# SBUF layout: a spacer tensor ahead of the feed-forward working buffers that reuse the attention phase's memory

A Trainium2 kernel in raw Bass, reviewed for correctness before it was run.

## The reference

~~~python
import numpy as np
import jax
import jax.numpy as jnp
def _softmax(x, axis=-1):
    return jax.nn.softmax(x, axis=axis)
def _gelu(x):
    return jax.nn.gelu(x, approximate=True)
def _silu(x):
    return jax.nn.silu(x)
def _sigmoid(x):
    return jax.nn.sigmoid(x)
def _layernorm(x, axis=-1, eps=1e-05):
    m = jnp.mean(x, axis=axis, keepdims=True)
    v = jnp.var(x, axis=axis, keepdims=True)
    return (x - m) / jnp.sqrt(v + eps)
def _scatter_add(tgt, idx, src, axis=0):
    return tgt.at[idx].add(src)
def _segment_sum(src, seg, n):
    return jax.ops.segment_sum(src, seg, n)
kernel_name = 'mk_seq_preln_d1_jaxref_r4_123956'
def setup_inputs(seed: int=0):
    np.random.seed(seed)
    _w = jnp.asarray
    def _L0_attn_setup():
        import jax, jax.numpy as jnp
        import numpy as np
        B, S, D, H = (4, 1024, 256, 16)
        DH = D // H
        key = jax.random.key(seed)
        ks = jax.random.split(key, 6)
        std = 0.02
        return {'hidden_states': jax.random.normal(ks[0], (B, S, D), jnp.float32), 'Wq': jax.random.normal(ks[1], (D, D), jnp.float32) * std, 'bq': jnp.zeros((D,), jnp.float32), 'Wqa': jax.random.normal(ks[2], (D, H), jnp.float32) * std, 'bqa': jnp.zeros((H,), jnp.float32), 'Wk': jax.random.normal(ks[3], (D, D), jnp.float32) * std, 'bk': jnp.zeros((D,), jnp.float32), 'Wka': jax.random.normal(ks[4], (D, H), jnp.float32) * std, 'bka': jnp.zeros((H,), jnp.float32), 'Wt': jax.random.normal(ks[5], (D, D), jnp.float32) * std, 'bt': jnp.zeros((D,), jnp.float32)}
    _L0_attn_in = _L0_attn_setup()
    def _L0_ffn_setup():
        import jax, jax.numpy as jnp
        import numpy as np
        D, H, O, E, TOPK = (256, 1024, 256, 8, 2)
        B, S = (4, 256)
        key = jax.random.key(seed)
        ks = jax.random.split(key, 12)
        std = 0.02
        return {'hidden_states': jax.random.normal(ks[0], (B, S, D), dtype=jnp.float32), 'norm_weight': jnp.ones((D,), dtype=jnp.float32), 'router_w': jax.random.normal(ks[1], (E, D), dtype=jnp.float32) * std, 'sw1': jax.random.normal(ks[2], (D, H), dtype=jnp.float32) * (1.0 / np.sqrt(D)), 'sb1': jnp.zeros((H,), dtype=jnp.float32), 'sw2': jax.random.normal(ks[3], (H, O), dtype=jnp.float32) * (1.0 / np.sqrt(H)), 'sb2': jnp.zeros((O,), dtype=jnp.float32), 'ew1': jax.random.normal(ks[4], (E, D, H), dtype=jnp.float32) * (1.0 / np.sqrt(D)), 'eb1': jnp.zeros((E, H), dtype=jnp.float32), 'ew2': jax.random.normal(ks[5], (E, H, O), dtype=jnp.float32) * (1.0 / np.sqrt(H)), 'eb2': jnp.zeros((E, O), dtype=jnp.float32)}
    _L0_ffn_in = _L0_ffn_setup()
    _d = {'L0_attn_hidden_states': _L0_attn_in['hidden_states'], 'L0_attn_Wq': _L0_attn_in['Wq'], 'L0_attn_bq': _L0_attn_in['bq'], 'L0_attn_Wqa': _L0_attn_in['Wqa'], 'L0_attn_bqa': _L0_attn_in['bqa'], 'L0_attn_Wk': _L0_attn_in['Wk'], 'L0_attn_bk': _L0_attn_in['bk'], 'L0_attn_Wka': _L0_attn_in['Wka'], 'L0_attn_bka': _L0_attn_in['bka'], 'L0_attn_Wt': _L0_attn_in['Wt'], 'L0_attn_bt': _L0_attn_in['bt'], 'L0_ffn_norm_weight': _L0_ffn_in['norm_weight'], 'L0_ffn_router_w': _L0_ffn_in['router_w'], 'L0_ffn_sw1': _L0_ffn_in['sw1'], 'L0_ffn_sb1': _L0_ffn_in['sb1'], 'L0_ffn_sw2': _L0_ffn_in['sw2'], 'L0_ffn_sb2': _L0_ffn_in['sb2'], 'L0_ffn_ew1': _L0_ffn_in['ew1'], 'L0_ffn_eb1': _L0_ffn_in['eb1'], 'L0_ffn_ew2': _L0_ffn_in['ew2'], 'L0_ffn_eb2': _L0_ffn_in['eb2']}
    _x0 = _d['L0_attn_hidden_states']
    _d['L0_attn_hidden_states'] = jax.random.normal(jax.random.fold_in(jax.random.key(seed), 1), (2, 2048, 256), dtype=_x0.dtype)
    del _x0
    return _d
def reference(L0_attn_hidden_states, L0_attn_Wq, L0_attn_bq, L0_attn_Wqa, L0_attn_bqa, L0_attn_Wk, L0_attn_bk, L0_attn_Wka, L0_attn_bka, L0_attn_Wt, L0_attn_bt, L0_ffn_norm_weight, L0_ffn_router_w, L0_ffn_sw1, L0_ffn_sb1, L0_ffn_sw2, L0_ffn_sb2, L0_ffn_ew1, L0_ffn_eb1, L0_ffn_ew2, L0_ffn_eb2):
    def _L0_attn_ref(hidden_states, Wq, bq, Wqa, bqa, Wk, bk, Wka, bka, Wt, bt):
        import jax, jax.numpy as jnp
        import numpy as np
        B, S, D, H = (4, 1024, 256, 16)
        DH = D // H
        b, s, dm = hidden_states.shape
        h = bqa.shape[0]
        dh = dm // h
        scale = 1.0 / np.sqrt(dh)
        mixed_q = hidden_states @ Wq + bq
        mixed_k = hidden_states @ Wk + bk
        q_score = (mixed_q @ Wqa + bqa) * scale
        q_w = jax.nn.softmax(q_score, axis=1)
        pooled_q = jnp.einsum('bsh,bshd->bhd', q_w, mixed_q.reshape(b, s, h, dh))
        pooled_q = pooled_q.reshape(b, 1, dm)
        mixed_qk = mixed_k * pooled_q
        k_score = (mixed_qk @ Wka + bka) * scale
        k_w = jax.nn.softmax(k_score, axis=1)
        pooled_k = jnp.einsum('bsh,bshd->bhd', k_w, mixed_qk.reshape(b, s, h, dh))
        wv = pooled_k[:, None, :, :] * mixed_q.reshape(b, s, h, dh)
        wv = wv.reshape(b, s, dm)
        return wv @ Wt + bt + mixed_q
    def _L0_ffn_ref(hidden_states, norm_weight, router_w, sw1, sb1, sw2, sb2, ew1, eb1, ew2, eb2):
        import jax, jax.numpy as jnp
        import numpy as np
        D, H, O, E, TOPK = (256, 1024, 256, 8, 2)
        B, S = (4, 256)
        b, s, d = hidden_states.shape
        var = jnp.mean(jnp.square(hidden_states), axis=-1, keepdims=True)
        normed = hidden_states * jax.lax.rsqrt(var + 1e-08) * norm_weight
        shared = jnp.maximum(normed @ sw1 + sb1, 0.0) @ sw2 + sb2
        flat = normed.reshape(-1, d)
        T = flat.shape[0]
        probs = jax.nn.sigmoid(flat @ router_w.T)
        scores, idx = jax.lax.top_k(probs, TOPK)
        w = scores / (jnp.sum(scores, axis=-1, keepdims=True) + 1e-06)
        comb = jnp.zeros((T, E), dtype=flat.dtype)
        comb = comb.at[jnp.arange(T)[:, None], idx].add(w)
        h = jnp.maximum(jnp.einsum('td,edh->teh', flat, ew1) + eb1[None, :, :], 0.0)
        eo = jnp.einsum('teh,eho->teo', h, ew2) + eb2[None, :, :]
        routed = jnp.einsum('teo,te->to', eo, comb)
        return shared + routed.reshape(b, s, -1)
    x = L0_attn_hidden_states
    x = x + _L0_attn_ref(_layernorm(x, axis=-1), L0_attn_Wq, L0_attn_bq, L0_attn_Wqa, L0_attn_bqa, L0_attn_Wk, L0_attn_bk, L0_attn_Wka, L0_attn_bka, L0_attn_Wt, L0_attn_bt)
    x = x + _L0_ffn_ref(_layernorm(x, axis=-1), L0_ffn_norm_weight, L0_ffn_router_w, L0_ffn_sw1, L0_ffn_sb1, L0_ffn_sw2, L0_ffn_sb2, L0_ffn_ew1, L0_ffn_eb1, L0_ffn_ew2, L0_ffn_eb2)
    return x
_drawn_inputs = setup_inputs
def setup_inputs(seed=0):
    import zlib
    import numpy as np
    out = dict(_drawn_inputs(seed))
    spreads = {'L0_attn_bq': (0.0, 0.1),
     'L0_attn_bqa': (0.0, 2.0),
     'L0_attn_bk': (0.0, 0.624),
     'L0_attn_bka': (0.0, 2.0),
     'L0_attn_bt': (0.0, 0.1),
     'L0_ffn_norm_weight': (1.0, 0.2),
     'L0_ffn_sb1': (0.0, 0.1),
     'L0_ffn_sb2': (0.0, 0.1),
     'L0_ffn_eb1': (0.0, 0.1),
     'L0_ffn_eb2': (0.0, 0.1)}
    factors = {'L0_attn_Wqa': 47.661, 'L0_attn_Wk': 25.165, 'L0_attn_Wka': 33.281, 'L0_attn_Wt': 5.296}
    for name, (base, spread) in spreads.items():
        noise = np.random.default_rng([zlib.crc32(name.encode()), seed]).standard_normal(out[name].shape)
        drawn = base * np.exp(spread * noise) if base else spread * noise
        out[name] = jnp.asarray(drawn.astype(out[name].dtype))
    for name, factor in factors.items():
        out[name] = (out[name] * factor).astype(out[name].dtype)
    return out
~~~

## The kernel before

This version passed the check below.

Parts that the change does not touch are left out, as marked.

~~~python
from contextlib import ExitStack
import numpy as np
import concourse.bass as bass
from concourse import mybir
ALU = mybir.AluOpType
ACT = mybir.ActivationFunctionType
F32 = mybir.dt.float32
F32R = mybir.dt.float32r
BF16 = mybir.dt.bfloat16
I32 = mybir.dt.int32
U32 = mybir.dt.uint32
X = mybir.AxisListType.X
P = 128
D, KD = 256, 2
H, MH = 1024, 8
E = 8
NH = 16
B, S = 2, 2048
T = B * S
NT = T // P
CH = 4
NC = NT // CH
GRP = [(0, 8), (8, 16), (16, 24), (24, 32)]
ZGRP = [(0, 8), (8, 16), (16, 24), (24, 32)]
ROWS = {"S": 4, "A": 4, "B": 2, "C": 1}
PATTERN = "BACABBACABACABBACABACACABAC"
NA, NBT, NCT = (PATTERN.count(k) for k in "ABC")
SLOTS = NA + NBT + NCT
UNITS = 4 * NA + 2 * NBT + NCT
ROW_B, ROW_C, ROW_END = 4 * NA * P, (4 * NA + 2 * NBT) * P, UNITS * P
SH = NT // 4
SA = 5
SZ = SH - SA
FIND = 2
CW = 72
NP = 2 * NT
PAIRS = 8
MAXU = T // P
W2 = KD * H
EPS_LN, EPS_RMS, EPS_W = 1e-5, 1e-8, 1e-6
SCALE = float(D // NH) ** -0.5
C_ID, C_TRI, C_ONE = 0, P, 2 * P
C_EYE = 3 * P
C_HM = C_EYE + KD * D
C_IOTA = C_HM + KD * NH
C_SCAN = C_IOTA + E
C_THR = C_SCAN + E * NT
C_RHO = C_THR + E * MAXU
C_CUM = C_RHO + SLOTS * E
C_LANE = C_CUM + 3 * E
C_TILE = C_LANE + P
C_ROW = C_TILE + NP
C_HILO = C_ROW + 1
C_ALL = C_HILO + 1
A_WQT = 0
A_WQA = KD * D
A_WKA = A_WQA + KD * 32
A_BQ = A_WKA + KD * 32
A_BK = A_BQ + KD
A_RW = A_BK + KD
A_BQA = A_RW + KD * 32
A_BKA = A_BQA + 1
A_WQ = A_BKA + 1
A_WK, A_WT, A_WKT = A_WQ + KD * D, A_WQ + 2 * KD * D, A_WQ + 3 * KD * D
A_ALL = A_WKT + KD * D
def build(nc, x, consts, attn, norm, bt, wpack, b1pack, b2pack, out):
    with ExitStack() as ctx:
        def sb(name, shape, dt=F32):
            return ctx.enter_context(nc.sbuf_tensor(name, shape, dt))
        def ps(name, shape):
            return ctx.enter_context(nc.psum_tensor(name, shape, F32))
        def sem(name):
            return ctx.enter_context(nc.semaphore(name))
        zs = nc.dram_tensor("token_in", [T, D], F32).ap()
        ys = nc.dram_tensor("token_out", [2 * T, D], F32).ap()
        sb("ahead_of_rows", [P, 96])
        x_sb = sb("x_sb", [P, NT, D])
        with ExitStack() as experts:
            w3 = experts.enter_context(nc.sbuf_tensor("w3", [P, 2, W2], F32R))
        with ExitStack() as projection:
            xlow = projection.enter_context(nc.sbuf_tensor("xlow", [P, SH, KD, 512], F32R))
        xT = sb("xT", [P, SH, KD, 512])
        cst = sb("cst", [P, C_ALL])
        nw = sb("nw", [P, KD])
        zscale = sb("zscale", [P, NT])
        dred = sb("dred", [P, B, KD])
        pq = sb("pq", [P, B, KD])
        pk = sb("pk", [P, B, KD])
        small = sb("small", [P, B, 8])
        mrow = sb("mrow", [1, B, 32])
        top = sb("top", [P, 8, NT])
        posm = sb("posm", [P, E, NT])
        sel = posm[:].rearrange("p e t -> p (e t)")[:, 0:P]
        own = posm[:].rearrange("p e t -> p (e t)")[:, P:P + 32]
        dtmp = posm[:].rearrange("p e t -> p (e t)")[:, P + 32:P + 32 + B * KD * NH].rearrange("p (b k h) -> p b k h", b=B, k=KD)
        half = posm[:].rearrange("p e t -> p (e t)")[:, P + 96:P + 104]
        cnt = sb("cnt", [P, 3, E])
        cum = sb("cum", [P, 3, E])
        ends = sb("ends", [P, 3, E])
        offs = sb("offs", [P, 3, E])
        edge = sb("edge", [P, 2, E])
        lift = sb("lift", [P, 2, E])
        half_u, whole_u, over = sb("half_u", [P, E]), sb("whole_u", [P, E]), sb("over", [P, E])
        base = sb("base", [P, 4])
        slots = sb("slots", [P, SLOTS + 2 * NBT + 4 * NCT])
        eid = sb("eid", [P, SLOTS], I32)
        pos = sb("pos", [P, 2, NT], U32)
        dst = sb("dst", [P, CW], U32)
        src = sb("src", [P, CW], U32)
        b1 = sb("b1", [P, 2, MH])
        sb("ahead_of_raw", [P, 40])
        raw = sb("raw", [P, 2, W2])
        with ExitStack() as routing:
            routing.enter_context(nc.sbuf_tensor("two_slots", [P, 2, 2, W2], F32))
            unit_hot = [routing.enter_context(nc.sbuf_tensor(f"unit_hot{i}", [P, PAIRS, CW], BF16)) for i in range(2)]
            value_hot = [routing.enter_context(nc.sbuf_tensor(f"value_hot{i}", [P, PAIRS, 2, CW], BF16)) for i in range(2)]
            ones_hot = routing.enter_context(nc.sbuf_tensor("ones_hot", [P, NT * E], BF16))
            tri_hot = routing.enter_context(nc.sbuf_tensor("tri_hot", [P, 2, P], BF16))
        w = sb("w", [P, 3, 2, W2], F32R)
        whi, wlo = ([pair[:, i, :] for pair in (w[:, 0], w[:, 1], w[:, 2], w3)] for i in range(2))
        xhigh = [w[:, 1 + b].rearrange("p s (i k n) -> p (s i) k n", k=KD, n=512) for b in range(B)]
        b2 = sb("b2", [P, 2, D])
        b2s = sb("b2s", [P, D])
        with ExitStack() as routing:
            lane_hot = routing.enter_context(nc.sbuf_tensor("lane_hot", [P, 2, PAIRS, P], BF16))
        xin = sb("xin", [P, 2, 4, D])
        with ExitStack() as projection:
            projection.enter_context(nc.sbuf_tensor("mixes", [P, B, KD, D], F32))
            mhl = projection.enter_context(nc.sbuf_tensor("mhl", [P, 2, KD, D], F32R))
        fold = sb("fold", [P, 2, B, KD, D])
        gt = fold[:, 0]
        flat = fold[:].rearrange("p a b k d -> p (a b k d)")
        prob = flat[:, 0:B * 512].rearrange("p (b n) -> p b n", b=B)
        route = flat.rearrange("p (r n) -> p r n", r=8)
        pr, pr2, ra, oh1, oh2, oh = (route[:, i, :].rearrange("p (t e) -> p t e", e=E) for i in range(6))
        tot, inc = (route[:, i, :].rearrange("p (e t) -> p e t", e=E) for i in (6, 7))
        thr = route[:, 2, :].rearrange("p (e m) -> p e m", e=E)
        bcmp = flat[:, 0:(SLOTS + NBT + 2 * NCT) * E].rearrange("p (n e) -> p n e", e=E)
        late = flat[:, 4 * NT * E:]
        place = late[:, 0:2 * NP].rearrange("p (s n) -> p s n", s=2)
        part = late[:, 2 * NP:4 * NP].bitcast(U32).rearrange("p (s n) -> p s n", s=2)
        found = late[:, 4 * NP:4 * NP + 3 * CW].rearrange("p (s c) -> p s c", s=3)
        yo = flat[:, 0:4 * D].rearrange("p (r d) -> p r d", r=4)
        with ExitStack() as early:
            z_sb = early.enter_context(nc.sbuf_tensor("z_sb", [P, NT, D], F32))
            att = early.enter_context(nc.sbuf_tensor("att", [P, A_ALL], F32))
            cpair = early.enter_context(nc.sbuf_tensor("cpair", [P, B, D], F32R))
            one2 = early.enter_context(nc.sbuf_tensor("one2", [P, P], F32R))
            stats = early.enter_context(nc.sbuf_tensor("stats", [P, NT, 6], F32))
            ssum, sdif, sm2, mean, var, vare, rstd, nmr = (
                early.enter_context(nc.sbuf_tensor(name, [P, NT], F32))
                for name in ("ssum", "sdif", "sm2", "mean", "var", "vare", "rstd", "nmr"))
            gk = early.enter_context(nc.sbuf_tensor("gk", [P, KD, B, 32], F32))
            pool_sb = early.enter_context(nc.sbuf_tensor("pool_sb", [P, B, KD, NH], F32))
        xhl = sb("xhl", [P, KD, 2, 512], F32R)
        hid = sb("hid", [P, 4, 512])
        hhi = sb("hhi", [P, MH * 512], F32R)
        hlo = sb("hlo", [P, MH * 512], F32R)
        RING = 4
        ring = [xT[:, r].rearrange("p k n -> p (k n)").rearrange("p (k t d) -> p k t d", k=2, t=2) for r in range(RING)]
        psT = ps("psT", [P, 2, 512])
        psU = ps("psU", [P, 4, 512])
        psD = ps("psD", [P, 2, 512])
        ident = cst[:, C_ID:C_ID + P]
        tri = cst[:, C_TRI:C_TRI + P]
        ones = cst[:, C_ONE:C_ONE + P]
        iota = cst[:, C_IOTA:C_IOTA + E].rearrange("p (o e) -> p o e", o=1).to_broadcast([P, NT, E])
        wq = att[:, A_WQ:A_WQ + KD * D].rearrange("p (k n) -> p k n", k=KD)
        wk = att[:, A_WK:A_WK + KD * D].rearrange("p (k n) -> p k n", k=KD)
        wt = att[:, A_WT:A_WT + KD * D].rearrange("p (k n) -> p k n", k=KD)
        wqT = att[:, A_WQT:A_WQT + KD * D].rearrange("p (k n) -> p k n", k=KD)
        wkT = att[:, A_WKT:A_WKT + KD * D].rearrange("p (k n) -> p k n", k=KD)
        wqa = att[:, A_WQA:A_WQA + KD * 32].rearrange("p (k n) -> p k n", k=KD)
        wka = att[:, A_WKA:A_WKA + KD * 32].rearrange("p (k n) -> p k n", k=KD)
        rw_in = att[:, A_RW:A_RW + KD * 32]
        rwT = posm[:].rearrange("p e t -> p (e t)")[:, 0:KD * 32].rearrange("p (k n) -> p k n", k=KD)
        hm = cst[:, C_HM:C_HM + KD * NH].rearrange("p (k h) -> p k h", k=KD)
        eye = cst[:, C_EYE:C_EYE + KD * D].rearrange("p (k n) -> p k n", k=KD)
        spare = xin[:].rearrange("p b t n -> p b (t n)")
        eT = spare[:, :, 0:512].rearrange("p b (i g h) -> p b i g h", i=4, g=4)
        pooled = spare[:, :, 512:512 + D]
        bt_bc = spare[:, 0, 768:768 + D]
        bqrep = spare[:, 1, 768:832].rearrange("p (k h) -> p k h", k=KD)
        aq = spare[:, 1, 832:896].rearrange("p (k h) -> p k h", k=KD)
        bk_ = spare[:, 1, 896:1024].rearrange("p (b k h) -> p b k h", b=B, k=KD)
        crow, chi = xin[0:2, 0, 0, 0:D], xin[0:2, 0, 1, 0:D]
        lgT = flat[:, 0:1024].rearrange("p (r n) -> p r n", r=2)
        x_rows = x.rearrange("b (p t) d -> b p t d", p=P)
        out_rows = out.rearrange("b (p t) d -> b p t d", p=P)
        def tiles_of(rows, a, z):
            b = a * B // NT
            return rows[b][:, a - b * NT // B:z - b * NT // B, :]
        zs_rows = zs.rearrange("(n p) d -> p n d", p=P)
        ys_rows = ys.rearrange("(k n p) d -> k p n d", k=2, p=P)
        lanes = cst[:, C_LANE:C_LANE + P].rearrange("p (o j) -> p o j", o=1)
        tiles = cst[:, C_TILE:C_TILE + NP].rearrange("p (n o) -> p n o", o=1)
        C_POOL, C_HEAD = 0, D
        C_FOLD, C_SB, C_SUM, C_MAX = 0, 2 * P, 2 * P, 3 * P
        def wide(ap, n):
            return ap.rearrange("p (o n) -> p o n", o=1).to_broadcast([ap.shape[0], P // n, n])
        first_loaded = [sem(f"first_loaded{n}") for n in range(CH)]
        x_loaded = [sem(f"x_loaded{c}") for c in range(NC)]
        cst_loaded, table_loaded, att_loaded, fold_loaded = sem("cst_loaded"), sem("table_loaded"), sem("att_loaded"), sem("fold_loaded")
        nw_loaded, bt_loaded, rw_ready = sem("nw_loaded"), sem("bt_loaded"), sem("rw_ready")
        raw_loaded = [sem("raw_loaded0"), sem("raw_loaded1")]
        b1_loaded, b2_loaded = [sem("b1_loaded0"), sem("b1_loaded1")], [sem("b2_loaded0"), sem("b2_loaded1")]
        w_hi = [sem("w1_hi"), sem("w2_hi")]
        w_lo = [sem("w1_lo"), sem("w2_lo")]
        xhi_ready, xlo_ready = sem("xhi_ready"), sem("xlo_ready")
        hhi_ready, hlo_ready, rank_read = sem("hhi_ready"), sem("hlo_ready"), sem("rank_read")
        xin_loaded = [sem("xin_loaded0"), sem("xin_loaded1")]
        z_stored = [sem(f"z_stored{i}") for i in range(4)]
        unit_hot_ready, lane_hot_ready, value_hot_ready = sem("unit_hot_ready"), sem("lane_hot_ready"), sem("value_hot_ready")
        found_ps = sem("found_ps")
        y_stored = [sem(f"y_stored{r}") for r in range(4)]
        idx_ready = sem("idx_ready")
        bias_loaded = sem("bias_loaded")
        bias_added = sem("bias_added")
        dve_step, pool_step = sem("dve_step"), sem("pool_step")
        var_ready, rstd_ready, fill_ready = sem("var_ready"), sem("rstd_ready"), sem("fill_ready")
        nmr_ready, xn_even, xn_odd = sem("nmr_ready"), sem("xn_even"), sem("xn_odd")
        xnT_ps, xnT_ready = sem("xnT_ps"), sem("xnT_ready")
        fold_ps, aq_ready = sem("fold_ps"), sem("aq_ready")
        def by_batch(name):
            return [sem(f"{name}{b}") for b in range(B)]
        score_ps, rowmax_ready, rowmaxT_ps = by_batch("score_ps"), by_batch("rowmax_ready"), by_batch("rowmaxT_ps")
        headmax_ready, max_ps, bias_ready = by_batch("headmax_ready"), by_batch("max_ps"), by_batch("bias_ready")
        prob_ready, probT_ps, probT_ready = by_batch("prob_ready"), by_batch("probT_ps"), by_batch("probT_ready")
        pooled_ps, rsum_ready, pooled_div = by_batch("pooled_ps"), by_batch("rsum_ready"), by_batch("pooled_div")
        pooledT_ps, pooled_sb, headed_ps = by_batch("pooledT_ps"), by_batch("pooled_sb"), by_batch("headed_ps")
        gk_ready, key_ps, key_ready = by_batch("gk_ready"), by_batch("key_ps"), by_batch("key_ready")
        mix_ready, m_ps, m_ready, crow_ready = by_batch("mix_ready"), by_batch("m_ps"), by_batch("m_ready"), by_batch("crow_ready")
        proj_ps, x1_ready = sem("proj_ps"), sem("x1_ready")
        xhigh_ready, xlow_ready = sem("xhigh_ready"), sem("xlow_ready")
        m_low, crow_ps = by_batch("m_low"), by_batch("crow_ps")
        var2_ready, zscale_ready = sem("var2_ready"), sem("zscale_ready")
        z_even, z_odd, zT_ps, zT_ready = sem("z_even"), sem("z_odd"), sem("zT_ps"), sem("zT_ready")
        nmr2_ready = sem("nmr2_ready")
        logits_sb, lgT_ps = sem("logits_sb"), sem("lgT_ps")
        logits_ps, el_ready, onehot_ready = sem("logits_ps"), sem("el_ready"), sem("onehot_ready")
        rank_ps, routed = sem("rank_ps"), sem("routed")
        up_ps, hid_ready, down_done, out_done = sem("up_ps"), sem("hid_ready"), sem("down_done"), sem("out_done")
        blkT_ps = sem("blkT_ps")
        combined_half = sem("combined_half")
        token_rows = [sem(f"token_rows{r}") for r in range(RING)]
        combined, out_stored = sem("combined"), sem("out_stored")
        kinds = "S" * SA + PATTERN + "S" * SZ
        NG = len(kinds)
        nrow = [ROWS[k] for k in kinds]
        steps = [4 if k == "C" else 2 * ROWS[k] for k in kinds]
        G0 = [sum(steps[:g]) for g in range(NG + 1)]
        L0 = [sum(2 * r for r in nrow[:g]) for g in range(NG + 1)]
        lows_before = [L0[g] + max(0, j - 2 if kinds[g] == "C" else j) for g in range(NG) for j in range(steps[g])]
        Q0 = [sum(nrow[:g]) for g in range(NG + 1)]
        use = [min(max(g - SA + 1, 0), SLOTS + 1) for g in range(NG)]
        nth = [kinds[:g].count(kinds[g]) for g in range(NG)]
        late_w1 = [g > 0 and kinds[g - 1] + kinds[g] == "CA" for g in range(NG)]
        slot_of = [nth[g] + {"A": 0, "B": NA, "C": NA + NBT}[kinds[g]] for g in range(SA, SA + SLOTS)]
        unit_of = [{"A": 4 * nth[g], "B": 4 * NA + 2 * nth[g], "C": 4 * NA + 2 * NBT + nth[g]}[kinds[g]]
                   for g in range(SA, SA + SLOTS)]
        high_by_dve = [j < 4 if g == 0 else kinds[g] in "BC" or (g >= SA + SLOTS and j % 4 == 3) for g in range(NG) for j in range(2 * nrow[g])]
        casts = [sum(high_by_dve[:i + 1]) for i in range(L0[NG - 1] + 2 * nrow[-1])]
        QX = Q0[SA + SLOTS] - Q0[SA]
        rows_of_side = [sum(nrow[SA + i] for i in range(j + 1) if i % 2 == j % 2) for j in range(SLOTS)]
        by_dve = [t for a, z in GRP for t in range(a, z) if t % 2 == 0 or (z <= 16 and t == z - 1)]
        by_act = [t for t in range(NT) if t not in by_dve]
        block = ctx.enter_context(nc.Block())
        @block.sync
        def _(sp):
            def load_x(c):
                sp.dma_start(x_sb[:, c * CH:(c + 1) * CH, :],
                             tiles_of(x_rows, c * CH, (c + 1) * CH)).then_inc(x_loaded[c], 16)
            for n in range(CH):
                sp.dma_start(x_sb[:, 2 * n:2 * n + 2, :], tiles_of(x_rows, 2 * n, 2 * n + 2)).then_inc(first_loaded[n], 16)
            load_x(2)
            sp.dma_start(cst[:, 0:C_EYE], consts[:, 0:C_EYE]).then_inc(cst_loaded, 16)
            load_x(3)
            sp.wait_ge(first_loaded[CH - 1], 16)
            sp.dma_start(att[:, 0:A_WQ], attn[:, 0:A_WQ]).then_inc(fold_loaded, 16)
            load_x(4)
            sp.wait_ge(x_loaded[2], 16)
            for c in range(5, NC):
                load_x(c)
            sp.dma_start(att[:, A_WQ:A_ALL], attn[:, A_WQ:A_ALL]).then_inc(att_loaded, 16)
            sp.dma_start(nw[:, :], norm).then_inc(nw_loaded, 16)
            sp.dma_start(cst[:, C_EYE:C_ALL], consts[:, C_EYE:C_ALL]).then_inc(table_loaded, 16)
            sp.dma_start(bt_bc[:, :], bt.to_broadcast([P, D])).then_inc(bt_loaded, 16)
            def matrix(u, h, e):
                if u >= 1:
                    sp.wait_ge(w_lo[h], u)
                src = wpack[e] if isinstance(e, int) else wpack[bass.ds(e, 1)].rearrange("a p n -> (a p) n")
                sp.dma_start(raw[:, h, :], src[:, h * W2:(h + 1) * W2]).then_inc(raw_loaded[h], 16)
            def up_bias(u, e):
                one = b1pack[e] if isinstance(e, int) else b1pack[bass.ds(e, 1)].rearrange("a p n -> (a p) n")
                sp.dma_start(b1[:, u % 2, :], one).then_inc(b1_loaded[u % 2], 16)
            def down_bias(u, e):
                two = b2pack[e:e + 1, :] if isinstance(e, int) else b2pack[bass.ds(e, 1), :]
                sp.dma_start(b2[:, u % 2, :], two.to_broadcast([P, D])).then_inc(b2_loaded[u % 2], 16)
            matrix(0, 0, E)
            matrix(0, 1, E)
            up_bias(0, E)
            down_bias(0, E)
            sp.dma_start(b2s[:, :], b2pack[E:E + 1, :].to_broadcast([P, D])).then_inc(bias_loaded, 16)
            for c in range(NC):
                sp.wait_ge(z_even, 2 * (c + 1))
                sp.wait_ge(z_odd, 2 * (c + 1))
                sp.dma_start(zs_rows[:, c * CH:(c + 1) * CH, :],
                             z_sb[:, c * CH:(c + 1) * CH, :]).then_inc(z_stored[c // 2], 16)
            def store_rows(n):
                t = 2 * n
                sp.wait_ge(combined, 2 * n + 2)
                if t >= 4 * SA:
                    sp.wait_ge(out_done, Q0[SA + SLOTS] + t - 4 * SA + 2)
                sp.dma_start(tiles_of(out_rows, t, t + 2), x_sb[:, t:t + 2, :]).then_inc(out_stored, 16)
            def expert_id(j):
                return sp.value_load(eid[0:1, slot_of[j]:slot_of[j] + 1], min_val=0, max_val=E - 1)
            sp.wait_ge(routed, 1)
            e = expert_id(0)
            matrix(1, 0, e)
            matrix(1, 1, e)
            up_bias(1, e)
            down_bias(1, e)
            e = expert_id(1)
            matrix(2, 0, e)
            for j in range(SLOTS):
                g, u = SA + j, j + 1
                matrix(u + 1, 1, e)
                if u + 2 <= SLOTS + 1:
                    after = expert_id(j + 2) if j + 2 < SLOTS else E
                    matrix(u + 2, 0, after)
                sp.wait_ge(hid_ready, G0[g])
                up_bias(u + 1, e)
                sp.wait_ge(out_done, Q0[g])
                down_bias(u + 1, e)
                e = after
            for r in range(4):
                sp.wait_ge(y_stored[r], 16 * len(range(r, QX, 4)))
            sp.wait_ge(w_lo[1], SLOTS + 2)
            for n in range(NT // 2):
                if n >= RING:
                    sp.wait_ge(combined, 2 * (n - RING) + 2)
                for k in range(2):
                    sp.dma_start(ring[n % RING][:, k, :, :], ys_rows[k][:, 2 * n:2 * n + 2, :]).then_inc(token_rows[n % RING], 16)
                if n >= RING:
                    store_rows(n - RING)
            for n in range(NT // 2 - RING, NT // 2):
                store_rows(n)
            sp.wait_ge(out_stored, 16 * NT // 2)
        @block.gpsimd
        def _(pool):
            nc.gpsimd.memset(half[:], -0.5).then_inc(pool_step, 1)
            pool.wait_ge(pool_step, 1)
            for i, (a, z) in enumerate(GRP):
                pool.wait_ge(var_ready, i + 1)
                nc.gpsimd.tensor_tensor(rstd[:, a:z], vare[:, a:z], half[:, 0:z - a], ALU.pow).then_inc(rstd_ready, 1)
# ... lines 356 to 950 left out
        def _(dve):
# ... lines 952 to 956 left out
            V = nc.vector
# ... lines 958 to 1494 left out
def constants():
# ... lines 1496 to 1504 left out
    c[:, C_SCAN:C_SCAN + E * NT] = np.tile(np.arange(NT) > 0, E)
    c[:, C_THR:C_THR + E * MAXU] = np.tile(np.arange(MAXU) * P, E)
    first = np.concatenate([np.arange(NA) * 4 * P, ROW_B + np.arange(NBT) * 2 * P, ROW_C + np.arange(NCT) * P])
    c[:, C_RHO:C_RHO + SLOTS * E] = np.repeat(first, E)
    c[:, C_CUM:C_CUM + 3 * E] = np.tile(np.arange(E) > 0, 3)
# ... lines 1510 to 1516 left out
def kernel(**inputs):
# ... lines 1518 to 1520 left out
    A, F = "L0_attn_", "L0_ffn_"
# ... lines 1522 to 1544 left out
    for name, v in arrays.items():
        v = np.ascontiguousarray(v)
        feeds["in_" + name] = v
        args.append(nc.dram_tensor("in_" + name, v.shape, mybir.dt.from_np(v.dtype), kind="ExternalInput").ap())
    out = nc.dram_tensor("out", (B, S, D), F32, kind="ExternalOutput").ap()
# ... lines 1550 to 1552 left out
~~~

## The change

The kernel places its SBUF tensors by hand and already uses unnamed spacers such as `ahead_of_rows` and `ahead_of_raw` to set start addresses. This version adds one more, `ahead_of_packed`, of 64 floats per partition. It moves the packed high/low activations `xhl`, and the hidden buffers `hid`, `hhi` and `hlo` behind them, 256 bytes up. No instruction, semaphore or shape changes.

~~~diff
--- before.py
+++ after.py
@@ -151,8 +151,9 @@
                 early.enter_context(nc.sbuf_tensor(name, [P, NT], F32))
                 for name in ("ssum", "sdif", "sm2", "mean", "var", "vare", "rstd", "nmr"))
             gk = early.enter_context(nc.sbuf_tensor("gk", [P, KD, B, 32], F32))
             pool_sb = early.enter_context(nc.sbuf_tensor("pool_sb", [P, B, KD, NH], F32))
+        sb("ahead_of_packed", [P, 64])
         xhl = sb("xhl", [P, KD, 2, 512], F32R)
         hid = sb("hid", [P, 4, 512])
         hhi = sb("hhi", [P, MH * 512], F32R)
         hlo = sb("hlo", [P, MH * 512], F32R)
~~~

## The check

The check is the build for the chip, then a run in the instruction-level simulator with its race detector on. The run must end, and the outputs must be finite and agree with the reference within bounds. The ways it can end:

A. it passes
B. a data race: two accesses to the same memory (SBUF, PSUM or DRAM) that nothing orders, a PSUM bank conflict among them
C. a semaphore race: a wait that different increments can meet, or an increment or clear that is not ordered with a wait and can change what the wait sees
D. deadlock or hang: instructions wait on each other for ever, whether the build finds the cycle, the simulator stops, or the run times out
E. NaN or inf turns up in an output or on the way
F. wrong values: finite, but they differ from the reference by more than the check allows
G. a read of memory that was never written or still holds another tile's data, or an access out of bounds
H. the build refuses the kernel: no space, an operand or instruction that the hardware rules do not allow, or a check of the builder such as low-precision accumulation
I. the chip stops the program with an error

## The review, before the run

The spacer holds no data, so only two things can change: the total space, and which old bytes the four moved buffers lie on.

**Space.** Offsets are in floats per partition. Assume 32-byte rounding and 128 bytes of builder constants at the bottom. The existing spacers support this model: `x_sb` lands at 128 and `raw` at 19584 = 153·128, both on 512-byte boundaries.
- The later starts are `w` 23680, `b2` 35968, `xin` 36736 and `fold` 38784. The `early` region begins at 40832.
- `hlo` used to end at 53120 floats (212480 bytes) and now ends at 53184 (212736 bytes).
- The Trainium skill's page on SBUF gives about 208 KiB usable on trn2, which is 212992 bytes. It fits with about 200 bytes to spare. A coarser rounding would remove that margin, so a build refusal stays possible.

**Overlay.** The `early` stack closes before the spacer, so `xhl` to `hlo` reuse the bytes of `z_sb`, `att`, `cpair`, `stats` and the rest. `z_sb` stays at 40832, with tile t at 40832 + 256t. Before the change the fit was exact:
- `xhl` (2048 floats) covered tiles 0–7.
- `hid` (2048) covered tiles 8–15.
- `hhi` (4096) covered tiles 16–31.
- `hlo` started where `att` starts, at 49024.

The stores of `z_sb` signal at the same granularity: `z_sb[:, c * CH:(c + 1) * CH, :]).then_inc(z_stored[c // 2], 16)`. Each `z_stored[i]` counts two chunks of four tiles, so it reaches 32 for tiles 8i to 8i+7. That is one semaphore for `xhl`, one for `hid` and two for `hhi`.

After the change:
- `xhl` is 40896–42944. Its last 64 floats, `xhl[:, 1, 1, 448:512]`, lie on columns 0–63 of `z_sb` tile 8, which `z_stored[1]` covers.
- `hid` is 42944–44992. `hid[:, 3, 448:512]` lies on tile 16, which `z_stored[2]` covers.
- `hhi` is 44992–49088. Its fourth 512-column block now crosses from tile 23 into tile 24, which `z_stored[3]` covers. Its last 64 floats fall on `att[:, 0:64]`.
- `hlo` is 49088–53184, still over the remaining `early` tensors. Those tensors end near 53064.

**What orders these.** The consumers' waits lie in omitted lines. If the first writer of `xhl` waits only for `z_stored[0]`, its low half for k = 1 overwrites bytes that the DMA of tiles 8–11 may still be reading. `hid` slot 3 against the store of tiles 16–19 has the same shape.

Issuing all stores from `sp` is no protection: `z_stored[0]` counts only the stores of chunks 0 and 1, so it says nothing about chunk 2. The `z_even` and `z_odd` counts order the stores after the normalisation writes. They do not order the stores before a later overwrite.

If every writer first waits for all four semaphores, the shift is harmless. A gather needing every row could use one semaphore at 128. Splitting the count four ways, with sizes matching the buffers exactly, points to per-buffer waits.

**Checked and found safe.**
- Counts: no increment or wait changes, so a new deadlock or semaphore race is unlikely.
- `hhi` tail on `att[:, 0:64]`: this is `wqT`, an attention weight that should be consumed before the last block of `hhi` is written.
- `hlo` on statistics and attention weights: the region was already overlaid. The shift only moves block edges by 64 floats.
- Alignment: 256 bytes is a multiple of the fp32 element size, and shapes and strides are unchanged.
- PSUM, DRAM tensors and `ring` (views of `xT`) do not move.
- Uninitialised data: nothing reads the spacer, and the moved buffers keep their writers.
- Numerics: the arithmetic is unchanged. Corrupted `token_in` rows would be a consequence of the overlap, and the race detector should report first.

Least trust: the first trip's write to the end of `xhl` against the store of `z_sb` tile 8, then `hid` slot 3 against tile 16.

Chances: A 16%, B 67%, C 1%, D 1%, E 1%, F 4%, G 3%, H 7%, I 0%.

Forecast: B

## The result

The version failed with a data race.

~~~text
RaceCondition: Single-core race (core 0)
WRITE(xhl) without proper synchronization with prior op READ(z_sb) that updates z_stored1 to 16, but this WRITE only waited on z_stored1 >= 0. The prior op is SDMA packets on HWDGE queue of SP (qSPDynamicHW) engines 0,1,2,3,4,5,6,7,8,9,10,11,12,13,14,15 (#23 on engine 0).
Prior Instruction I-83 :  SP DMACopy wait:S[z_odd]>=6 out=[dt.float32@token_in_set+262144:[[256, 128], [32768, 4], [1, 256]]] in=[dt.float32@z_sb_set+2048:[[8192, 128], [256, 4], [1, 256]]] queue=qSPDynamicHW mode=Copy oob_is_err=True cce_op=AluOpType.bypass single_packet=False ant_dge_precooked=True  update:S[z_stored1]+=16
Current Instruction I-9378 : DVE TensorTensor out=[dt.float32r@xhl_set+1536:[[2048, 128], [1, 512]]] in=[dt.float32@xT_set+512:[[8192, 128], [1, 512]], dt.float32@xhl_set+1024:[[2048, 128], [1, 512]]] op=AluOpType.subtract  update:S[xlo_ready]++1
~~~

## The repair

A later version passed the same check. Against the failing version:

~~~diff
--- before.py
+++ after.py
@@ -135,30 +135,30 @@
         pr, pr2, ra, oh1, oh2, oh = (route[:, i, :].rearrange("p (t e) -> p t e", e=E) for i in range(6))
         tot, inc = (route[:, i, :].rearrange("p (e t) -> p e t", e=E) for i in (6, 7))
         thr = route[:, 2, :].rearrange("p (e m) -> p e m", e=E)
         bcmp = flat[:, 0:(SLOTS + NBT + 2 * NCT) * E].rearrange("p (n e) -> p n e", e=E)
         late = flat[:, 4 * NT * E:]
         place = late[:, 0:2 * NP].rearrange("p (s n) -> p s n", s=2)
         part = late[:, 2 * NP:4 * NP].bitcast(U32).rearrange("p (s n) -> p s n", s=2)
         found = late[:, 4 * NP:4 * NP + 3 * CW].rearrange("p (s c) -> p s c", s=3)
         yo = flat[:, 0:4 * D].rearrange("p (r d) -> p r d", r=4)
+        sb("ahead_of_packed", [P, 64])
         with ExitStack() as early:
             z_sb = early.enter_context(nc.sbuf_tensor("z_sb", [P, NT, D], F32))
             att = early.enter_context(nc.sbuf_tensor("att", [P, A_ALL], F32))
             cpair = early.enter_context(nc.sbuf_tensor("cpair", [P, B, D], F32R))
             one2 = early.enter_context(nc.sbuf_tensor("one2", [P, P], F32R))
             stats = early.enter_context(nc.sbuf_tensor("stats", [P, NT, 6], F32))
             ssum, sdif, sm2, mean, var, vare, rstd, nmr = (
                 early.enter_context(nc.sbuf_tensor(name, [P, NT], F32))
                 for name in ("ssum", "sdif", "sm2", "mean", "var", "vare", "rstd", "nmr"))
             gk = early.enter_context(nc.sbuf_tensor("gk", [P, KD, B, 32], F32))
             pool_sb = early.enter_context(nc.sbuf_tensor("pool_sb", [P, B, KD, NH], F32))
-        sb("ahead_of_packed", [P, 64])
         xhl = sb("xhl", [P, KD, 2, 512], F32R)
         hid = sb("hid", [P, 4, 512])
         hhi = sb("hhi", [P, MH * 512], F32R)
         hlo = sb("hlo", [P, MH * 512], F32R)
         RING = 4
         ring = [xT[:, r].rearrange("p k n -> p (k n)").rearrange("p (k t d) -> p k t d", k=2, t=2) for r in range(RING)]
         psT = ps("psT", [P, 2, 512])
         psU = ps("psU", [P, 4, 512])
         psD = ps("psD", [P, 2, 512])
~~~

## Which parts matter

Each of these was run through the same check:

- only the part of the repair at lines 144 to 144 (from `with ExitStack() as early:`) of the failing version: was refused by the build ("ValueError: Tensor name 'ahead_of_packed' already used (TensorDebugInfo(tensor_name='ahead_of_packed', format='NC', shape=VecI64([128, 64]))) /   line 1552, in kernel: build(nc, *args, out) /   line 156, in build: sb("ahead_of_packed", [P, 64])")
- only the part of the repair at lines 155 to 155 (from `sb("ahead_of_packed", [P, 64])`) of the failing version: passed the check

## Why

**Where the fault is.** The spacer is declared after the `early` stack has closed:

`sb("ahead_of_packed", [P, 64])`

By then the allocator has returned to the address where `z_sb` began. The spacer takes the first 64 floats per partition of that region, and `xhl` starts 64 floats above `z_sb`. `z_sb` itself does not move.

**What the shift breaks.** `xhl` holds KD · 2 · 512 = 2048 floats per partition, and one tile of `z_sb` holds 256.
- Before the change, `xhl` lay on `z_sb` offsets 0–2047, which are tiles 0–7.
- After it, `xhl` lies on offsets 64–2111. The last 64 floats are columns 0–63 of tile 8.

The stores out of `z_sb` signal by pairs of four-tile chunks:

`z_sb[:, c * CH:(c + 1) * CH, :]).then_inc(z_stored[c // 2], 16)`

Tiles 0–7 therefore belong to `z_stored[0]`, and tile 8 is the first tile of `z_stored[1]`. Buffer and semaphore matched exactly before the change. The added line moved the buffer past the edge and left every wait as it was.

**The message, in numbers.** The prior read is at `z_sb_set+2048` with `[256, 4]`, so it covers tiles 8–11. Its wait `S[z_odd]>=6` equals 2 * (c + 1) for c = 2, and 2 // 2 gives `z_stored[1]`.

The flagged write is at `xhl_set+1536`, 512 floats long. That is `xhl[:, 1, 1, :]`, the low half for k = 1. Counted from `z_sb` it covers 1600–2111, so it meets tile 8 at 2048–2111. The tool says this write "only waited on z_stored1 >= 0". Nothing ordered it after the DMA's read of those bytes.

**The repair.** It has two parts: the spacer is removed from its place after the block, and it is declared before `with ExitStack() as early:`.
- Removing the late declaration alone passed. This gives back the kernel before the change, with `xhl` on tiles 0–7.
- Adding the early declaration alone was refused, because the name `ahead_of_packed` was then used twice. That run says nothing about the race.

The removal therefore cures the race. The early declaration is not needed for that. With both parts, `z_sb` and `xhl` rise together by 64 floats. `xhl` and the hidden buffers keep their new addresses, and the overlay fits the semaphores again.

This is a real cure and does not merely silence the check: the bytes a writer overwrites are again the ones its waits cover. Another route would be to make the writer of that part of `xhl` also wait for `z_stored[1]`. This was not run, and the other shifted buffers might need the like.

**Not settled.** The tool's message names one race. By the same arithmetic `hid` now reaches into tile 16 and the third quarter of stores, and `hhi` into `att`. Whether those writes were also unordered depends on waits in the omitted lines. The failing version reached the simulator, so space was not the obstacle.

## On a chip

It could do harm on a chip: if the VectorE write came before the DMA had read tile 8, low-half residues would be stored into `token_in` in place of columns 0–63 of that tile's rows. This rests on the code and on the Trainium skill's DMA page, by which only the full completion count shows that a transfer is done, so an earlier store's semaphore does not stand in for a later one's. Whether the timing would ever let the write win is not shown.

## The review in hindsight

The review was right. The deciding step was to place `xhl` against `z_sb` before and after the spacer, and then to set both against `z_stored[c // 2]`. That gave "Its last 64 floats, `xhl[:, 1, 1, 448:512]`, lie on columns 0–63 of `z_sb` tile 8, which `z_stored[1]` covers", which is the buffer, tile and semaphore in the tool's message.

The waits of the `xhl` writers are in omitted lines. The review inferred per-buffer waits from the exact fit of buffer sizes to the four semaphores, and it kept a chance for a pass if every writer waited for all four. The run showed that this write did not wait for `z_stored[1]`.

Its absolute addresses rested on an assumed base. The relative offsets, which the verdict needed, did not.

## What to carry to other kernels

When buffers reuse the bytes of an earlier phase, a spacer is a change to synchronisation: recompute which old bytes each later buffer covers and which semaphore guards them. Do this most carefully where split semaphores match buffer edges exactly, since a shift of 64 floats was enough here. If the later buffers must move, declare the spacer before the scope whose memory they reuse, so that both phases move together. Do not count on the issuing queue for order, because DMAs issued from one engine need not complete in the order of issue.
